# A change to a kernel

A Trainium2 kernel in raw Bass. Each change is traced through the code before it is run; then its result is given, and at the end why.

## The inputs

From the reference program:

~~~python
kernel_name = 'mk_xattn_ffn_d1_seqx_r2_d8b2bf'
~~~

The reference program's inputs, by name, type and shape:

~~~text
x: float32 [8, 512, 512]
ctx_1024: float32 [8, 512, 512]
L0_xattn_Wq: float32 [512, 512]
L0_xattn_bq: float32 [512]
L0_xattn_Wk: float32 [512, 512]
L0_xattn_bk: float32 [512]
L0_xattn_Wv: float32 [512, 512]
L0_xattn_bv: float32 [512]
L0_xattn_Wo: float32 [512, 512]
L0_xattn_bo: float32 [512]
L0_ffn_w1: float32 [2048, 512]
L0_ffn_b1: float32 [2048]
L0_ffn_w2: float32 [512, 2048]
L0_ffn_b2: float32 [512]
~~~

## The kernel

This version passes the check below. Parts that the changes do not touch are left out, as marked.

~~~python
import math
from contextlib import ExitStack
import concourse.bass as bass
from concourse import mybir
ALU = mybir.AluOpType
ACT = mybir.ActivationFunctionType
AX = mybir.AxisListType
F32, F32R, BF16 = mybir.dt.float32, mybir.dt.float32r, mybir.dt.bfloat16
I32, U8, I8 = mybir.dt.int32, mybir.dt.uint8, mybir.dt.int8
BYTES = {F32: 4, F32R: 4, I32: 4, BF16: 2, U8: 1, I8: 1}
P = 128
HALF = 64
HEADS = 16
LN_EPS = 1e-5
Q_EPS = 1e-8
FAR = 1e30
LARGE = 3e38
class Count:
    def __init__(self, sem):
        self.sem, self.before, self.inside, self.turns = sem, 0, 0, 0
    def loop(self, i, first, each):
        self.each, self.first = each, first
        self.before, self.inside, self.turns = self.before + self.inside - first * each, 0, i * each
    def end(self, trips):
        assert self.inside == self.each, (self.inside, self.each)
        self.before, self.inside, self.turns = self.before + self.each * (self.first + trips), 0, 0
    def link(self, eng, instruction):
        instruction.then_inc(self.sem, 1)
        self.inside += 1
        eng.wait_ge(self.sem, self.turns + (self.before + self.inside))
def build(nc, x, ctx_in, wq, bq, wk, bk, wv, bv, wo, bo, w1, b1, w2, b2, out):
    B, S, D = x.shape
    F = w1.shape[0]
    DK = D // HEADS
    KT = D // P
    HG = P // DK
    TT = S // P
    FT = F // P
    NT = B * TT
    UN = KT * TT
    SCALE = 1.0 / math.sqrt(DK)
# ... lines 42 to 58 left out
    def w1_table(*slots):
        return {(W1_FROM + g + u // UN, u % UN): 4 * g + i for g in range(FT // 4) for i, u in enumerate(slots)}
# ... lines 61 to 64 left out
    def main_uses(b, u):
        return ((fill_first if b == 0 else fill_back).get(u, []) + (fill_last if b == B - 1 else fill if b > 0 or u > 0 else {}).get(u, [])
                + ([] if b == B - 1 else fill_next.get(u, []))
                + ([("T", w1_turn_at[b, u])] if (b, u) in w1_turn_at else []))
    def small_uses(b, u):
        return [] if b == B - 1 else fill_small.get(u, []) + (small_first.get(u, []) if b == 0 else [])
    def batch_uses(b):
        return [use for u in range(UN) for use in small_uses(b, u) + main_uses(b, u)]
    def is_back(u, use):
        return use in fill_back.get(u, [])
    def is_next(u, use):
        return use in fill_next.get(u, []) + fill_small.get(u, [])
    ends = [("o", TT - 1)]
    ALL, SPLIT, GROUPS, OTHERS = "WCXKQkqVvOo", "WCX", "KQkq", "WCXVvOo"
    RING = 2
    HALVES = (range(HG // 2), range(HG // 2, HG))
# ... lines 81 to 84 left out
    def count(uses, kinds):
        return len([use for use in uses if use[0][0] in kinds])
    def number(kinds, b, use):
        return len([1 for _, (kind, _) in ring_uses[:ring_number[b, use]] if kind[0] in kinds])
    BEFORE_GROUPS = count(before_loop, GROUPS)
    BEFORE_OTHERS = count(before_loop, OTHERS)
    ALL_OTHERS = len([1 for _, (kind, _) in ring_uses if kind[0] in OTHERS])
    def ring_place(b, use):
        return (ring_number[b, use] - len(before_loop)) % RING
    with ExitStack() as stack:
        def sem(name):
            return stack.enter_context(nc.semaphore(name))
        start = (nc.sbuf_base + 31) // 32 * 32
        at = [start]
        def sb(name, shape, dt, where=None):
            size = (math.prod(shape[1:]) * BYTES[dt] + 31) // 32 * 32
            here = at[0] if where is None else where
            if where is None:
                at[0] += size
            return nc.alloc_sbuf_tensor_at(name, shape, dt, offset=here)
# ... lines 105 to 116 left out
        W, WT_at = {}, {}
# ... lines 118 to 154 left out
        w_nat = {n: sb(f"w_nat_{n}", [P, KT, D], F32, where)
                 for n, where in (("k", spare_at), ("q", attn_at), ("v", attn_at + KT * D * 4), ("o", spare_at + KT * D * 4))}
        w1T = sb("w1T", [P, KT, F], BF16, spare_at)
        w2_nat = sb("w2_nat", [P, KT, F], F32, xT_at)
        w2T = sb("w2T", [P, FT, D], BF16, WT_at["q"])
        x1_in_at = spare_at + FT * D * 2
        x1_in = sb("x1_in", [P, TT, D], F32, x1_in_at)
# ... lines 162 to 194 left out
        QT = FT // 4
        GROUP = [3, 2, 3, 2]
        STAY = [sum(4 - g for g in GROUP[:q]) for q in range(QT)]
        STAYS = FT - sum(GROUP)
# ... lines 199 to 203 left out
        HQ = 8
# ... lines 205 to 216 left out
        ORDER = [B - 1] + list(range(B - 1))
        banks = stack.enter_context(nc.psum_tensor("banks", [P, 8, 512], F32))
        score_bank = [banks[:, h, :] for h in range(HG)]
        turn_bank = banks[:, 4, :]
        value_bank = banks[:, 5, 0:P]
        work_bank = [banks[:, i, :] for i in (6, 7)]
        early_bank = [banks[:, i, :] for i in (6, 7, 4, 5)]
        banks_67 = [banks[:, i, :] for i in (6, 7)]
        banks_45 = [banks[:, i, :] for i in (4, 5)]
        def x_bank(number):
            return (banks_67 + banks_45)[number] if number < TT else banks_67[number % 2]
        def sum_bank(k, t):
            return banks[:, k % 2 * TT + t, :]
        LAST_TILES = 5
        W2_PARTS, W2_AHEAD = KT * FT // 4, 4
        h_dram = nc.dram_tensor("h_groups", (B - 1, FT // 4, P, max(GROUP), S), F32, kind="Internal").ap()
        x1_dram = nc.dram_tensor("x1_rows", (NT, P, D), F32, kind="Internal").ap()
# ... lines 234 to 277 left out
        hmax_all = sem("hmax_all")
        w1_int8, w1_bf16, w1_turned, w1_placed = (sem(f"w1_{n}") for n in ("int8", "bf16", "turned", "placed"))
        x_int8, x_bf16, x_turned, x_placed = (sem(f"x_{n}") for n in ("int8", "bf16", "turned", "placed"))
        w2_bf16, w2_turned, w2_placed = (sem(f"w2_{n}") for n in ("bf16", "turned", "placed"))
# ... lines 282 to 303 left out
            def load_wrapping(dst, b, signal):
                sp.dma_start(dst[0:HALF], x_rows(b, S - HALF, HALF)).then_inc(signal, 16)
                sp.dma_start(dst[HALF:P], x_rows(b, 0, HALF)).then_inc(signal, 16)
            def x_rows(b, first, n):
                return x[bass.ds(b, 1), first:first + n, :].rearrange("b r d -> (b r) d")
            def c_rows(b, t):
                return ctx_in[bass.ds(b, 1), t * P:(t + 1) * P, :].rearrange("b r d -> (b r) d")
            def load_x(b):
                load_wrapping(x_nat[:, 0, :], b, x_in)
                sp.dma_start(x_nat[:, 1:TT, :],
                             x[bass.ds(b, 1), HALF:S - HALF, :].rearrange("b (t p) d -> p (b t) d", p=P)
                             ).then_inc(x_in, 16)
            def load_c(b):
                sp.dma_start(c_nat[:, :, :], ctx_in[bass.ds(b, 1), :, :].rearrange("b (t p) d -> p (b t) d", p=P)
                             ).then_inc(c_in, 16)
            def load_res(b, t):
                if t == 0:
                    load_wrapping(res[:, 0, :], b, res_in[0])
                else:
                    sp.dma_start(res[:, t, :], x_rows(b, t * P - HALF, P)).then_inc(res_in[t], 16)
            def store_x1(b, t):
                sp.wait_ge(x1_ready, b * TT + (t + 1))
                sp.dma_start(x1_dram[bass.ds(b * TT + t, 1), :, :].rearrange("n p d -> p (n d)"),
                             res[:, t, :]).then_inc(x1_out[t], 16)
# ... lines 328 to 340 left out
            def load_w1(g):
                sp.dma_start(w1_nat[:, :, :],
                             w1[4 * g * P:(4 * g + 4) * P, :].rearrange("(m p) d -> p m d", p=P)).then_inc(w1_in, 16)
            def load_w2_rows(m):
                if m > 0:
                    sp.wait_ge(w2_halves, 2 * m)
                sp.dma_start(w2_rows[:, :], w2[m * P:(m + 1) * P, :]).then_inc(w2_rows_in, 16)
            def load_x1(i, t):
                sp.dma_start(x1_in[:, t, :], x1_dram[bass.ds(i * TT + t, 1), :, :].rearrange("n p d -> p (n d)")
                             ).then_inc(x1_back[t], 16)
# ... lines 351 to 399 left out
            def load_res2(k, t):
                n = ORDER[k]
                sp.dma_start(x1_res[:, k % 2, t, :], x1_dram[n * TT + t, :, :]).then_inc(x1_res_in[k % 2][t], 16)
            def load_back(k, q):
                n, g = ORDER[k], (k - 1) % 2
                sp.wait_ge(h_out[q], 16 * (n + 1))
                sp.dma_start(back[g][q][:, :, :], h_dram[n, q, :, 0:GROUP[q], :]).then_inc(h_back[g][q], 16)
            def store_y(k, t):
                n = ORDER[k]
                sp.wait_ge(y_ready, k * TT + (t + 1))
                if t == 0:
                    sp.dma_start(out[n, S - HALF:S, :], y_out[0:HALF, 0, :]).then_inc(y_stored[0], 16)
                    sp.dma_start(out[n, 0:HALF, :], y_out[HALF:P, 0, :]).then_inc(y_stored[0], 16)
                else:
                    sp.dma_start(out[n, t * P - HALF:(t + 1) * P - HALF, :], y_out[:, t, :]).then_inc(y_stored[t], 16)
# ... lines 415 to 433 left out
        def _(pool):
# ... lines 435 to 446 left out
                                              fill=0.0, base=0, pattern=[[-1, P]], channel_multiplier=1))
            own.link(pool, pool.affine_select(out=outside[HALF:P, :], in_=outside[HALF:P, :], compare_op=ALU.is_ge,
                                              fill=0.0, base=-HALF, pattern=[[1, P]], channel_multiplier=-1))
            own.link(pool, pool.memset(sides_T[:, :, :], 1.0))
            own.link(pool, pool.affine_select(out=sides_T[:, 0, :], in_=sides_T[:, 0, :], compare_op=ALU.is_ge,
                                              fill=0.0, base=0, pattern=[[-1, P]], channel_multiplier=1))
            own.link(pool, pool.affine_select(out=sides_T[:, 1, :], in_=sides_T[:, 1, :], compare_op=ALU.is_gt,
                                              fill=0.0, base=0, pattern=[[1, P]], channel_multiplier=-1))
            pool.memset(far[:, :], FAR).then_inc(masks_ready, 1)
            def add_bias(b, t):
                pool.wait_ge(res_in[t], b * 32 + 32 if t == 0 else b * 16 + 16)
                pool.tensor_tensor(res[:, t, :], res[:, t, :], bo_row[:, :], ALU.add).then_inc(res_biased, 1)
            def newton(b, part, ready=None):
                y, t = rs_y[:, :].bitcast(F32), rs_t[:, :]
                if part == 0:
                    pool.wait_ge(x_vars, b + 1)
                for n in range(2):
                    own.link(pool, pool.tensor_tensor(t, y, y, ALU.mult))
                    own.link(pool, pool.tensor_tensor(t, t, rs_mh[:, :], ALU.mult))
                    own.link(pool, pool.tensor_tensor(t, t, three_halves[:, :], ALU.add))
                    last = pool.tensor_tensor(y, y, t, ALU.mult)
                    if ready is None or n == 0:
                        own.link(pool, last)
                    else:
                        last.then_inc(ready, 1)
            def x_norm(t):
                y = rs_y[:, :].bitcast(F32)
                own.link(pool, pool.tensor_tensor(x_nat[:, t, :], x_nat[:, t, :],
                                                  mean_var[:, t, 0:1].to_broadcast([P, D]), ALU.subtract))
                pool.tensor_tensor(x_nat[:, t, :], x_nat[:, t, :], y[:, t:t + 1].to_broadcast([P, D]), ALU.mult
                                   ).then_inc(x_normed, 1)
            def second_side(b, u):
                pool.wait_ge(pT_ready, b * UN + (u + 1))
                pool.tensor_tensor(pT[:, 2, :].rearrange("p (h q) -> p h q", h=HG),
                                   pT[:, 0, :].rearrange("p (h q) -> p h q", h=HG),
                                   sides_T[:, 1, :].unsqueeze(1).to_broadcast([P, HG, P]), ALU.mult).then_inc(pT_second, 1)
            def normalise(b, u):
                r = u % 4
                if u % 2 == 0:
                    pool.wait_ge(recip_ready, b * UN // 2 + (u // 2 + 1))
                pool.tensor_tensor(probs[:, r, :, :], probs[:, r, :, :],
                                   recip[:, r, :].unsqueeze(2).to_broadcast([P, HG, P]), ALU.mult
                                   ).then_inc(probs_ready, 1)
            def batch(b, first, last):
                for u in range(UN):
                    if u % 2 == 1:
                        second_side(b, u)
                    if u + 1 < UN:
                        normalise(b, u + 1)
                    elif not last:
                        normalise(b + 1, 0)
                    if u % 2 == 0:
                        second_side(b, u)
                    if not last:
                        if u in (5, 6):
                            newton(b + 1, u - 5)
                        if 7 <= u < 7 + TT:
                            x_norm(u - 7)
                    if UN - TT <= u:
                        add_bias(b, u - (UN - TT))
            newton(0, 0)
            newton(0, 1, roots_ready)
            normalise(0, 0)
            pool.wait_ge(bo_in, 16)
            batch(0, True, False)
            for b in range(1, B - 1):
                batch(b, False, False)
            batch(B - 1, False, True)
            pool.wait_ge(xmax_ready, 1)
            pool.partition_all_reduce(g_xall, g_xmax, P, bass.bass_isa.ReduceOp.max).then_inc(xmax_all, 1)
            pool.wait_ge(hmax_ready, 1)
            pool.partition_all_reduce(g_hall, g_hmax, P, bass.bass_isa.ReduceOp.max).then_inc(hmax_all, 1)
            pool.wait_ge(hq_ready, B * FT)
            for t in (2, 3):
                pool.wait_ge(x1_res_in[(B - 1) % 2][t], (B - 1) // 2 * 16 + 16)
                pool.tensor_tensor(x1_res[:, (B - 1) % 2, t, :], x1_res[:, (B - 1) % 2, t, :], b2_row[:, :], ALU.add
                                   ).then_inc(last_res_ready, 1)
        @block.tensor
        def _(pe):
            def three(bank, lhs, rhs, steps, ready, wait_for_last=None):
                n = 0
                for s in steps:
                    if wait_for_last is not None and s == steps[-1]:
                        wait_for_last()
                    (lh, ll), (rh, rl) = lhs(s), rhs(s)
                    for a, c in ((lh, rh), (lh, rl), (ll, rh)):
                        mm = pe.matmul(bank, a, c, start=(n == 0), stop=(n == 3 * len(steps) - 1))
                        n += 1
                mm.then_inc(ready, 1)
            def pair(two, *index):
                return tuple(part[index] for part in two)
            every = slice(None)
            def cut(i, n=P):
                return slice(i * n, (i + 1) * n)
            def emptied(i):
                b, use = ring_uses[i]
                kinds, signal = ((GROUPS, groups_done) if use[0] in GROUPS else ("T", w1_placed) if use[0] == "T"
                                 else (OTHERS, work_done))
                pe.wait_ge(signal, number(kinds, b, use) + 1)
            def emptied_early(n):
                use = before_loop[n]
                kinds, signal = (GROUPS, groups_done) if use[0] in GROUPS else (OTHERS, work_done)
                pe.wait_ge(signal, count(before_loop[:n], kinds) + 1)
            def work(use, bank, b, parity, seen):
                kind, i = use
                if kind[0] == "W":
                    if i == 0:
                        pe.wait_ge(w_in[kind[1]], 16)
                    for m in range(KT):
                        tr = pe.transpose(bank[:, cut(m)], w_nat[kind[1]][:, m, cut(i)], ident[:, :])
                    tr.then_inc(work_ready, 1)
                elif kind in "CX":
                    if kind == "X":
                        pe.wait_ge(x_normed, b * TT + (i + 1))
                    else:
                        pe.wait_ge(c_in, b * 16 + 16)
                    for k in range(KT):
                        src = c_nat[:, i, cut(k)] if kind == "C" else x_nat[:, i, cut(k)]
                        tr = pe.transpose(bank[:, cut(k)], src, ident[:, :])
                    tr.then_inc(work_ready, 1)
                elif kind in GROUPS:
                    src = cT if kind in "Kk" else xT
                    if i == 0:
                        seen([("C" if kind == "K" else "X", TT - 1), ("W" + kind.lower(), KT - 1)])
                    three(bank, lambda k: pair(W[kind.lower()], every, k, cut(i)),
                          lambda k: pair(src, every, k, every), range(KT), work_ready)
                elif kind in "Vv":
                    seen([("C", i), ("Wv", KT - 1)])
                    three(bank, lambda k: pair(cT, every, k, cut(i)),
                          lambda k: pair(W["v"], every, k, every), range(KT), work_ready)
                elif kind == "T":
                    pe.wait_ge(w1_bf16, i + 1)
                    for k in range(KT):
                        tr = pe.transpose(bank.bitcast(BF16)[:, cut(k)], w1_b[:, cut(k)], ident_b[:, :])
                    tr.then_inc(w1_turned, 1)
                else:
                    three(bank, lambda c: pair(aT, every, c, cut(i)),
                          lambda c: pair(W["o"], every, c, every), range(KT), work_ready,
                          lambda: pe.wait_ge(attn_lo, b * UN + (UN - TT + i + 1)))
            def scores(b, p):
                c, j = divmod(2 * p, TT)
                if j == 0:
                    if c >= 2:
                        pe.wait_ge(groups_done, number(GROUPS, b, ("Q", c)) + 1)
                    elif b == 0 and c == 1:
                        pe.wait_ge(groups_done, number(GROUPS, b, ("q", c)) + 1)
                    elif b == 0:
                        pe.wait_ge(groups_done, BEFORE_GROUPS)
                    else:
                        pe.wait_ge(groups_done, number(GROUPS, b - 1, ("Q", c)) + 1)
                if not (isinstance(b, int) and b == 0 and p == 0):
                    pe.wait_ge(exps_ready, b * UN // 2 + p)
                for n in range(2):
                    for h in range(HG):
                        rows = slice(h * DK, (h + 1) * DK)
                        k, o = k_group[rows, c % 2, :], score_bank[h][:, n * 2 * P:(n + 1) * 2 * P]
                        if j + n == 0:
                            k = k.rearrange("p (a n) -> p a n", a=TT)[:, ::1 - TT, :]
                            o = o.rearrange("p (a k) -> p a k", a=2)
                        else:
                            k = k[:, (j + n - 1) * P:(j + n + 1) * P]
                        mm = pe.matmul(o, q_group[rows, c % 2, cut(j + n)], k, start=True, stop=True,
                                       tile_position=(h * DK, 0))
                mm.then_inc(scores_ready, 1)
            def turn_probs(b, u):
                pe.wait_ge(probs_ready, b * UN + (u + 1))
                if not (isinstance(b, int) and b == 0 and u == 0):
                    pe.wait_ge(pT_first, b * UN + u)
                for h in range(HG):
                    tr = pe.transpose(turn_bank[:, cut(h)], probs[:, u % 4, h, :], ident[:, :])
                tr.then_inc(turned_ready, 1)
            def values(b, u, parity):
                c, j = divmod(u, TT)
                if isinstance(b, int) and b == 0:
                    if u in (0, 2):
                        pe.wait_ge(work_done, number(OTHERS, 0, ("v", 3 - u // 2)) + 1)
                elif u == 0:
                    pe.wait_ge(work_done, number(OTHERS, b - 1, ("V", TT - 1)) + 1)
                if not (isinstance(b, int) and b == 0 and u == 0):
                    pe.wait_ge(attn_lo, b * UN + u)
                for i, t, signal in ((0, (j - 1) % TT, pT_first), (1, j, pT_second)):
                    pe.wait_ge(signal, b * UN + (u + 1))
                    for h in range(HG):
                        first = c * P + h * DK
                        mm = pe.matmul(value_bank[h * DK:(h + 1) * DK, :], vN[:, parity, t, first:first + DK],
                                       pT[:, 1 + i, cut(h)], start=(i == 0), stop=(i == 1), tile_position=(0, h * DK))
                mm.then_inc(values_ready, 1)
            def turn_tile(src, place, bank, number, widened, turned):
                pe.wait_ge(widened, number + 1)
                for k in range(4):
                    tr = pe.transpose(bank.bitcast(BF16)[:, cut(k)], src[:, place, cut(k)], ident_b[:, :])
                tr.then_inc(turned, 1)
            def turn_x(number):
                if number >= TT:
                    pe.wait_ge(x_placed, number - 1)
                turn_tile(xqb, number % TT, x_bank(number), number, x_bf16, x_turned)
            def turn_w2(number):
                if number >= 2:
                    pe.wait_ge(w2_placed, number - 1)
                turn_tile(wb, number % 2, banks_45[number % 2], number, w2_bf16, w2_turned)
            def idle_products(n, bank):
                for _ in range(n):
                    pe.matmul(bank, W["o"][0][:, 0, 0:P], W["o"][0][:, 1, :], start=True, stop=True)
            def seen_before(uses):
                pe.wait_ge(work_done, max(count(before_loop[:before_loop.index(v)], OTHERS) for v in uses) + 1)
            pe.wait_ge(ident_ready, 1)
            for n, use in enumerate(before_loop):
                if n >= 4:
                    emptied_early(n - 4)
                work(use, early_bank[n % 4], 0, 0, seen_before)
                if use == ("Wv", KT - 1):
                    scores(0, 0)
            pe.wait_ge(work_done, BEFORE_OTHERS)
            pe.wait_ge(groups_done, BEFORE_GROUPS)
            def batch(b, parity, first, last):
                def seen(uses):
                    pe.wait_ge(work_done, number(OTHERS, b, uses[0]) + 1)
                def fill_work(u, use):
                    i = ring_number[b, use]
                    if i >= len(before_loop) + RING:
                        emptied(i - RING)
                    shift = -1 if is_back(u, use) else 1 if is_next(u, use) else 0
                    work(use, work_bank[ring_place(b, use)], b + shift,
                         (parity + shift) % 2, (lambda uses: None) if use[0] == "v" else seen)
                for u in range(UN):
                    if u % 2 == 0:
                        if u + 2 < UN:
                            scores(b, u // 2 + 1)
                        elif not last:
                            scores(b + 1, 0)
                    turn_probs(b, u)
                    if last and not main_uses(b, u):
                        n = min(ring_number[b, use] for v in range(u, UN) for use in main_uses(b, v))
                        emptied(n - RING)
                        idle_products(6, work_bank[(n - len(before_loop)) % RING])
                    for use in small_uses(b, u) + main_uses(b, u):
                        fill_work(u, use)
                    values(b, u, parity)
            batch(0, 0, True, False)
            for b in range(1, B - 1):
                batch(b, b % 2, False, False)
            batch(B - 1, 1, False, True)
            for use in ends:
                emptied(ring_number[B, use] - RING)
                work(use, work_bank[ring_place(B, use)], B - 1, 1, None)
            for n in range(W2_AHEAD):
                turn_w2(n)
                idle_products(4 if n < W2_AHEAD - 1 else 14, banks[:, 0, :])
            pe.wait_ge(work_done, ALL_OTHERS)
            pe.wait_ge(w2_placed, W2_AHEAD)
            for t in range(TT):
                turn_x(t)
            pe.wait_ge(w1_placed, FT)
            def first_product(n):
                pe.wait_ge(x_placed, n * TT + TT)
                for f in range(FT):
                    if n * FT + f >= 4:
                        pe.wait_ge(acc1_taken, n * FT + (f - 3))
                    for k in range(KT):
                        mm = pe.matmul(banks[:, f % 4, :], w1T[:, k, cut(f)], xqT[:, k, cut(n % 2, S)],
                                       start=(k == 0), stop=(k == KT - 1))
                    mm.then_inc(acc1_ready, 1)
                    if f % 4 == 2 and n < B - 1:
                        turn_x(n * TT + (TT + f // 4))
                    if f % 4 == 3 and W2_AHEAD + n * FT // 4 < W2_PARTS:
                        turn_w2(W2_AHEAD + n * FT // 4 + f // 4)
            for n in range(B):
                first_product(n)
            pe.wait_ge(w2_placed, W2_PARTS)
            def turn_row(i):
                pe.wait_ge(wide_ready, i + 1)
                for m in range(KT):
                    tr = pe.transpose(banks[:, 4 + i, cut(m)], wide[:, m, :], ident[:, :])
                tr.then_inc(row_turned, 1)
            turn_row(0)
            pe.wait_ge(acc1_taken, B * FT)
            for k in range(B):
                if k == 1:
                    pe.wait_ge(rows_ready, 2)
                if k >= 2:
                    pe.wait_ge(scaled_ready, (k - 1) * TT)
                for f in range(FT if k < B - 1 else FT - LAST_TILES):
                    pe.wait_ge(hq_ready, k * FT + (f + 1))
                    for t in range(TT):
                        mm = pe.matmul(sum_bank(k, t), hq[:, (k * FT + f) % HQ, cut(t)], w2T[:, f, :],
                                       start=(f == 0), stop=(f == FT - 1))
                    mm.then_inc(hq_used, 1)
                    if k == 0 and f == 9:
                        turn_row(1)
            for t in range(TT):
                for f in range(FT - LAST_TILES, FT):
                    if t == 0:
                        pe.wait_ge(hq_ready, (B - 1) * FT + (f + 1))
                    mm = pe.matmul(sum_bank(B - 1, t), hq[:, ((B - 1) * FT + f) % HQ, cut(t)], w2T[:, f, :],
                                   start=False, stop=(f == FT - 1))
                mm.then_inc(sums_closed, 1)
        @block.scalar
        def _(act):
            def hi_part(dst, src, bias=None, scale=1.0):
                return act.activation(dst, src, ACT.Identity, bias=0.0 if bias is None else bias, scale=scale)
            def place_of(use, two):
                kind, i = use
                return {"X": xT, "C": cT}[kind][two][:, :, i * P:(i + 1) * P]
            def take_hi(use, ready, bank):
                kind, i = use
                act.wait_ge(work_ready, ready + 1)
                if kind[0] == "W":
                    hi_part(W[kind[1]][0][:, i, :], bank, scale=-SCALE if kind == "Wq" else 1.0).then_inc(work_hi, 1)
                else:
                    hi_part(place_of(use, 0), bank.rearrange("p (k n) -> p k n", k=KT)).then_inc(work_hi, 1)
            def take_group(use, ready, bank, scores_done=None):
                kind, i = use
                group, bias = (k_group, bk_c) if kind in "Kk" else (q_group, bq_s)
                act.wait_ge(work_ready, ready + 1)
                if scores_done is not None and scores_done > 0:
                    act.wait_ge(scores_ready, scores_done)
                act.activation(group[:, i % 2, :], bank, ACT.Identity, bias=bias[:, i:i + 1]).then_inc(groups_done, 1)
            def exps(b, p, heads):
                if heads[0] == 0 and not (isinstance(b, int) and b == 0 and p < 2):
                    act.wait_ge(turned_ready, b * UN + (2 * p - 2))
                for h in heads:
                    act.wait_ge(max_ready, b * UN * HG // 2 + (p * HG + h + 1))
                    for n in range(2):
                        r = (2 * p + n) % 4
                        last = act.activation(probs[:, r, h, :], score_bank[h][:, n * 2 * P:n * 2 * P + P], ACT.Exp,
                                              scale=-1.0, bias=neg_max[:, r, h:h + 1], accum_out=row_sum[:, r, h:h + 1])
                if heads[-1] == HG - 1:
                    last.then_inc(exps_ready, 1)
            def take_turned(b, u):
                if not (isinstance(b, int) and b == 0 and u == 0):
                    act.wait_ge(values_ready, b * UN + u)
                act.wait_ge(turned_ready, b * UN + (u + 1))
                act.copy(pT[:, 0, :], turn_bank).then_inc(pT_ready, 1)
            def attn_high(b, u):
                c, j = divmod(u, TT)
                act.wait_ge(values_ready, b * UN + (u + 1))
                hi_part(aT[0][:, c, j * P:(j + 1) * P], value_bank).then_inc(attn_hi, 1)
            def to_bf16(dst, src, number, ring, rounded, widened, turned):
                act.wait_ge(rounded, number + 1)
                if number >= ring:
                    act.wait_ge(turned, number + 1 - ring)
                act.copy(dst[:, number % ring, :], src[:, number % ring, :]).then_inc(widened, 1)
            def w1_widen(n):
                act.wait_ge(w1_int8, n + 1)
                if n > 0:
                    act.wait_ge(w1_turned, n)
                act.copy(w1_b[:, :], w1_8[:, :]).then_inc(w1_bf16, 1)
            def w1_place(n, bank):
                act.wait_ge(w1_turned, n + 1)
                act.copy(w1T[:, :, n * P:(n + 1) * P],
                         bank.bitcast(BF16)[:, 0:4 * P].rearrange("p (k n) -> p k n", k=4)).then_inc(w1_placed, 1)
            def x_place(i, t):
                act.wait_ge(x_turned, i * TT + (t + 1))
                act.copy(xqT[:, :, i % 2 * S + t * P:i % 2 * S + (t + 1) * P],
                         x_bank(i * TT + t).bitcast(BF16)[:, 0:4 * P].rearrange("p (k n) -> p k n", k=4)
                         ).then_inc(x_placed, 1)
            for n, use in enumerate(before_loop):
                if use == ("K", 0):
                    act.wait_ge(small_in, 32)
                if use == ("Q", 0):
                    act.wait_ge(bq_scaled, 1)
                if use[0][0] in SPLIT:
                    take_hi(use, n, early_bank[n % 4])
                elif use[0] in GROUPS:
                    take_group(use, n, early_bank[n % 4])
                if use == ("V", 0):
                    exps(0, 0, range(HG))
            def batch(b, first, last):
                for u in range(UN):
                    take_turned(b, u)
                    for use in small_uses(b, u):
                        take_hi(use, number(ALL, b, use), work_bank[ring_place(b, use)])
                    after = (b, u // 2 + 1) if u + 2 < UN else None if last else (b + 1, 0)
                    if after:
                        exps(*after, HALVES[u % 2])
                    for use in main_uses(b, u):
                        if use[0] in GROUPS:
                            c = use[1] + (KT if is_next(u, use) else 0)
                            take_group(use, number(ALL, b, use), work_bank[ring_place(b, use)],
                                       b * UN // 2 + 2 * (c - 1))
                        if use[0] == "T":
                            w1_place(use[1], work_bank[ring_place(b, use)])
                    if (b, u) in w1_widen_at:
                        w1_widen(w1_widen_at[b, u])
                    attn_high(b, u)
            batch(0, True, False)
            for b in range(1, B - 1):
                batch(b, False, False)
            batch(B - 1, False, True)
            own = Count(act_own)
            act.wait_ge(w2_in, 16)
            act.wait_ge(w2_steps, 1)
            def w2_round(n):
                m, g = divmod(n, FT // 4)
                own.link(act, act.activation(w8[:, n % 2, :], w2_nat[:, m, g * 512:(g + 1) * 512], ACT.Identity,
                                             scale=inv_w2[:, m:m + 1]))
                if n >= 2:
                    act.wait_ge(w2_turned, n - 1)
                act.copy(wb[:, n % 2, :], w8[:, n % 2, :]).then_inc(w2_bf16, 1)
            def w2_place(n):
                m, g = divmod(n, FT // 4)
                act.wait_ge(w2_turned, n + 1)
                act.copy(w2T[:, 4 * g:4 * g + 4, m * P:(m + 1) * P],
                         banks_45[n % 2].bitcast(BF16)[:, 0:4 * P].rearrange("p (k n) -> p k n", k=4)
                         ).then_inc(w2_placed, 1)
            for n in range(W2_AHEAD):
                w2_round(n)
                if n > 0:
                    w2_place(n - 1)
            w2_place(W2_AHEAD - 1)
            for t in range(TT):
                to_bf16(xqb, xq8, t, TT, x_int8, x_bf16, x_turned)
                if t % 2 == 1:
                    x_place(0, t - 1)
            def first_pass(n):
                for t in range(TT):
                    part = W2_AHEAD + n * FT // 4 + t
                    if n < B - 1:
                        to_bf16(xqb, xq8, n * TT + (TT + t), TT, x_int8, x_bf16, x_turned)
                    if part < W2_PARTS:
                        w2_round(part)
                    if n < B - 1:
                        x_place(n + 1, t)
                    if part < W2_PARTS:
                        w2_place(part)
            for n in range(B):
                first_pass(n)
            act.wait_ge(h_steps, 1)
            def hidden(k):
                for f in range(FT):
                    q, i = divmod(f, 4)
                    stay = 4 - GROUP[q]
                    if i < stay:
                        tile = kept[ORDER[k] * STAYS + STAY[q] + i][:, :]
                    elif k == 0:
                        tile = ring[q][:, i - stay, :]
                    else:
                        tile = back[(k - 1) % 2][q][:, i - stay, :]
                        if i == stay:
                            act.wait_ge(h_back[(k - 1) % 2][q], 16 * ((k - 1) // 2 + 1))
                    if k * FT + f >= 4:
                        act.wait_ge(hq_ready, k * FT + (f - 3))
                    act.activation(h8[:, f % 4, :], tile, ACT.Relu, bias=h_bias[:, f:f + 1],
                                   scale=h_scale[:, f:f + 1]).then_inc(h8_ready, 1)
            for k in range(B):
                hidden(k)
        @block.vector
        def _(dve):
            own = Count(dve_own)
            def link(instruction):
                own.link(dve, instruction)
            def carry_waits(site):
                dve.memset(spare[:, site:site + 1], 0.0)
            def as_f32(ap):
                return ap.bitcast(F32)
            def lo_part(dst, src, hi, bias=None):
                if bias is None:
                    return dve.tensor_tensor(dst, src, as_f32(hi), ALU.subtract)
                return dve.scalar_tensor_tensor(out=dst, in0=src, scalar=bias, in1=as_f32(hi),
                                                op0=ALU.add, op1=ALU.subtract)
            def root_guess(v, y, mh):
                dve.tensor_scalar(y, v.bitcast(I32), -0.5, 1597463007.0, ALU.mult, ALU.add)
                return dve.tensor_scalar(mh, v, -0.5, None, ALU.mult)
            def inverse_root(v, y, mh, t):
                link(root_guess(v, y, mh))
                yf = y.bitcast(F32)
                for _ in range(4):
                    link(dve.tensor_tensor(t, yf, yf, ALU.mult))
                    link(dve.tensor_tensor(t, t, mh, ALU.mult))
                    link(dve.scalar_tensor_tensor(out=yf, in0=t, scalar=1.5, in1=yf, op0=ALU.add, op1=ALU.mult))
            def x_stats(b, t):
                if t == 0:
                    dve.wait_ge(x_in, b * 48 + 48)
                last = dve.bn_stats(stats6[:, t, :], x_nat[:, t, :])
                if t < TT - 1:
                    return
# ... lines 923 to 930 left out
                root_guess(rs_v[:, :], rs_y[:, :], rs_mh[:, :]).then_inc(x_vars, 1)
            def take(use, number_hi, ready, bank, b, parity):
                kind, i = use
                if kind[0] in SPLIT:
# ... lines 935 to 937 left out
                if kind == "Wq":
                    hi = W["q"][0][:, i, :]
                    dve.scalar_tensor_tensor(out=W["q"][1][:, i, :], in0=bank, scalar=-SCALE, in1=as_f32(hi),
                                             op0=ALU.mult, op1=ALU.subtract).then_inc(work_done, 1)
                elif kind[0] == "W":
                    lo_part(W[kind[1]][1][:, i, :], bank, W[kind[1]][0][:, i, :]).then_inc(work_done, 1)
                elif kind in "CX":
                    two = {"X": xT, "C": cT}[kind]
                    cols = slice(i * P, (i + 1) * P)
                    lo_part(two[1][:, :, cols], bank.rearrange("p (k n) -> p k n", k=KT), two[0][:, :, cols]
                            ).then_inc(work_done, 1)
                elif kind in "Vv":
                    dve.tensor_tensor(vN[:, parity, i, :], bank, bv_row[:, :], ALU.add).then_inc(work_done, 1)
                else:
                    dve.wait_ge(res_biased, b * TT + (i + 1))
                    carry_waits(1 + UN + 2 * i)
                    tile = res[:, i, :]
                    dve.tensor_tensor_reduce(tile, bank, tile, 1.0, -LARGE, ALU.add, ALU.max,
                                             res_max[:, i:i + 1]).then_inc(work_done, 1)
            def row_stats(i, done):
                dve.wait_ge(work_done, done + 1)
                link(dve.bn_stats(res_stats[:, i, :], res[:, i, :]))
                carry_waits(2 + UN + 2 * i)
                dve.bn_aggr(res_mv[:, i, :], res_stats[:, i, :]).then_inc(x1_ready, 1)
# ... lines 962 to 982 left out
            def reciprocal(b, p):
                r = 2 * p % 4
                dve.wait_ge(exps_ready, b * UN // 2 + (p + 1))
                dve.reciprocal(recip[:, r:r + 2, :], row_sum[:, r:r + 2, :]).then_inc(recip_ready, 1)
            def first_side(b, u):
                dve.wait_ge(pT_ready, b * UN + (u + 1))
                dve.tensor_tensor(pT[:, 1, :].rearrange("p (h q) -> p h q", h=HG),
                                  turn_bank.rearrange("p (h q) -> p h q", h=HG),
                                  sides_T[:, 0, :].unsqueeze(1).to_broadcast([P, HG, P]), ALU.mult).then_inc(pT_first, 1)
            def attn_low(b, u):
                c, j = divmod(u, TT)
                cols = slice(j * P, (j + 1) * P)
                dve.wait_ge(attn_hi, b * UN + (u + 1))
                lo_part(aT[1][:, c, cols], value_bank, aT[0][:, c, cols]).then_inc(attn_lo, 1)
            def w2_half(m, i):
                dve.wait_ge(w2_rows_in, 16 * (m + 1))
                dve.tensor_reduce(am2_halves[:, m, i:i + 1], w2_rows[:, i * (F // 2):(i + 1) * (F // 2)], AX.X, ALU.max,
                                  apply_absolute_value=True).then_inc(w2_halves, 1)
            def w2_scales():
                dve.wait_ge(w2_halves, 2 * KT)
                link(dve.tensor_reduce(am2[:, :], am2_halves[:, :, :], AX.X, ALU.max))
                link(dve.tensor_scalar(s_w2[:, :], am2[:, :], Q_EPS, 1.0 / 127.0, ALU.max, ALU.mult))
                dve.reciprocal(inv_w2[:, :], s_w2[:, :]).then_inc(w2_steps, 1)
            def w1_stats(n):
                two = slice(n, n + 2)
                dve.wait_ge(w1_in, 16 * (n // 4 + 1))
                link(dve.tensor_reduce(am1[:, two], w1_nat[:, n % 4:n % 4 + 2, :], AX.X, ALU.max, apply_absolute_value=True))
                link(dve.tensor_scalar(s_w1[:, two], am1[:, two], Q_EPS, 1.0 / 127.0, ALU.max, ALU.mult))
                link(dve.reciprocal(inv_w1[:, two], s_w1[:, two]))
            def w1_round(n):
                if n > 0:
                    dve.wait_ge(w1_bf16, n)
                dve.tensor_scalar(w1_8[:, :], w1_nat[:, n % 4, :], inv_w1[:, n:n + 1], None, ALU.mult).then_inc(w1_int8, 1)
# ... lines 1016 to 1035 left out
            def keep_stats(b):
                dve.wait_ge(x1_ready, b * TT + TT)
                dve.tensor_copy(x1_max[:, bass.ds(b * TT, TT)], res_max[:, :])
                link(dve.tensor_copy(x1_mean_var[:, bass.ds(b * TT, TT), :], res_mv[:, :, :]))
            stats_slots = {0: [0], 2: [1], 5: [2], 6: [3]}
            def batch(b, parity, first, last):
                def take_from(u, use):
                    shift = -1 if is_back(u, use) else 1 if is_next(u, use) else 0
                    take(use, number(SPLIT, b, use), number(ALL, b, use), work_bank[ring_place(b, use)],
                         b + shift, (parity + shift) % 2)
                for u in range(UN):
# ... lines 1047 to 1077 left out
                    if u == 12 and not first:
                        keep_stats(b - 1)
            batch(0, 0, True, False)
            for b in range(1, B - 1):
                batch(b, b % 2, False, False)
            batch(B - 1, 1, False, True)
            attn_low(B - 1, UN - 1)
            row_stats(TT - 2, number(OTHERS, B - 1, ("o", TT - 2)))
# ... lines 1086 to 1099 left out
            def x_round(i, t):
                dve.wait_ge(x1_back[t], i * 16 + 16)
                if i > 0:
                    dve.wait_ge(x_bf16, i * TT + (t + 1 - TT))
                col = i * TT + t
                dve.tensor_scalar(xq8[:, t, :], x1_in[:, t, :], x1_mean_var[:, bass.ds(col, 1), 0],
                                  n_a[:, bass.ds(col, 1)], ALU.subtract, ALU.mult).then_inc(x_int8, 1)
# ... lines 1107 to 1112 left out
            def first_product(n):
                for f in range(FT):
                    q, i = divmod(f, 4)
                    if i == 0 and n < B - 1:
                        x_round(n + 1, q)
                    stay, waits = 4 - GROUP[q], True
                    if i < stay:
                        m = n * STAYS + STAY[q] + i
                        tile = kept[m][:, :]
                        if res_at <= kept_places[m] < res_at + TT * D * 4:
                            dve.wait_ge(x1_out[(kept_places[m] - res_at) // (D * 4)], B * 16)
                        elif n == W2_FREE and f == 0:
                            dve.wait_ge(w2_turned, W2_PARTS)
                        else:
                            waits = False
                    else:
                        tile = ring[q][:, i - stay, :]
                        waits = i == stay and n > 0
                        if waits:
                            dve.wait_ge(h_out[q], 16 * n)
                    dve.wait_ge(acc1_ready, n * FT + (f + 1))
                    if waits:
                        carry_waits(f)
                    dve.tensor_tensor_reduce(tile, banks[:, f % 4, :], zero[:, :].to_broadcast([P, S]), 1.0, -LARGE,
                                             ALU.add, ALU.max, acc_max[:, f, n:n + 1]).then_inc(acc1_taken, 1)
            dve.memset(zero[:, :], 0.0).then_inc(zero_ready, 1)
            dve.wait_ge(zero_ready, 1)
            def round_bias(dst, b_, s_, n):
                ra, rb, rc = rnd_a[:, 0:n], rnd_b[:, 0:n], rnd_c[:, 0:n]
                big, magic = float(1 << 22), 1.5 * float(1 << 23)
                link(dve.reciprocal(ra, s_))
                link(dve.tensor_tensor(ra, b_, ra, ALU.mult))
                link(dve.tensor_scalar(rb, ra, big, -big, ALU.min, ALU.max))
                link(dve.tensor_tensor(ra, ra, rb, ALU.subtract))
                link(dve.tensor_scalar(rc, rb, magic, None, ALU.add))
                link(dve.tensor_scalar(rc, rc, magic, None, ALU.subtract))
                link(dve.tensor_tensor(ra, ra, rc, ALU.add))
                link(dve.tensor_tensor(dst, ra, s_, ALU.mult))
# ... lines 1151 to 1168 left out
            def round_b2():
                link(dve.tensor_scalar(scale2_c[:, :], s_w2[:, :], s_h, None, ALU.mult))
                round_bias(b2_c[:, :], b2_c[:, :], scale2_c[:, :], KT)
                dve.wait_ge(row_turned, 1)
                dve.tensor_copy(wide[:, :, :], b2_c[:, :].unsqueeze(2).to_broadcast([P, KT, P])).then_inc(wide_ready, 1)
            def scale_row():
                dve.tensor_scalar(scale2_row[:, :], banks[:, 4, :], s_h, None, ALU.mult).then_inc(rows_ready, 1)
            def b2_to_row():
                dve.wait_ge(row_turned, 2)
                dve.tensor_copy(b2_row[:, :], banks[:, 5, :]).then_inc(rows_ready, 1)
            def hidden(k, f):
                dve.wait_ge(h8_ready, k * FT + (f + 1))
                if k * FT + f >= HQ:
                    dve.wait_ge(hq_used, k * FT + (f + 1 - HQ))
                dve.tensor_copy(hq[:, (k * FT + f) % HQ, :], h8[:, f % 4, :]).then_inc(hq_ready, 1)
            def scaled(k, t):
                if k < B - 1:
                    dve.wait_ge(hq_used, k * FT + FT)
                else:
                    dve.wait_ge(sums_closed, t + 1)
                if k > 0:
                    dve.wait_ge(y_stored[t], k * (32 if t == 0 else 16))
                dve.tensor_tensor(y_out[:, t, :], sum_bank(k, t), scale2_row[:, :], ALU.mult).then_inc(scaled_ready, 1)
            def add_b2(k, t):
                dve.wait_ge(x1_res_in[k % 2][t], k // 2 * 16 + 16)
                dve.tensor_tensor(x1_res[:, k % 2, t, :], x1_res[:, k % 2, t, :], b2_row[:, :], ALU.add
                                  ).then_inc(res2_ready, 1)
            def row_out(k, t):
                dve.wait_ge(scaled_ready, k * TT + (t + 1))
                if k == B - 1 and t >= 2:
                    dve.wait_ge(last_res_ready, t - 1)
                else:
                    dve.wait_ge(res2_ready, k * TT + (t + 1))
                dve.tensor_tensor(y_out[:, t, :], y_out[:, t, :], x1_res[:, k % 2, t, :], ALU.add).then_inc(y_ready, 1)
# ... lines 1203 to 1224 left out
INPUTS = ["x", "ctx_1024", "L0_xattn_Wq", "L0_xattn_bq", "L0_xattn_Wk", "L0_xattn_bk", "L0_xattn_Wv", "L0_xattn_bv",
          "L0_xattn_Wo", "L0_xattn_bo", "L0_ffn_w1", "L0_ffn_b1", "L0_ffn_w2", "L0_ffn_b2"]
def kernel(**inputs):
# ... lines 1228 to 1232 left out
    for name in INPUTS:
        a = np.ascontiguousarray(inputs[name])
        arrays[f"in_{name}"] = a
        args.append(nc.dram_tensor(f"in_{name}", a.shape, mybir.dt.from_np(a.dtype), kind="ExternalInput").ap())
    args.append(nc.dram_tensor("out_0", inputs["x"].shape, F32, kind="ExternalOutput").ap())
# ... lines 1238 to 1241 left out
~~~

## The check

Each version is built for the chip and then run in the instruction-level simulator with its race detector on. The run must end, and the outputs must be finite and agree with the reference within bounds. A version can fail by a data race, a semaphore race, a deadlock, NaN or inf, wrong values, a read of memory that it has not written, or a refusal by the build. The simulator fills memory that was never written with NaN and refuses most reads of bytes that still belong to an earlier tile. The race detector takes semaphore waits and drains, with what follows from them, as order. Queue order serves between TensorE's matmuls and transposes, except in the row-tile case below; on another engine it does not order a compute instruction's write after an earlier compute instruction's read, whatever the distance. It also counts as data races, when nothing orders them, two engines on one PSUM bank and 32-partition quadrant, reads included; two matmuls from different row tiles of one tiling mode into one bank and quadrant; and two Pool instructions in which different Q7 cores both read or both write the same 16 partitions, the cores being counted from each operand's start partition. A wait on an engine's compute instruction covers its earlier compute instructions. Most reads of SBUF or PSUM bytes last written under another tensor's name are refused, padding included.

## Change 1, to the kernel above

~~~diff
--- before.py
+++ after.py
@@ -644,9 +644,9 @@
                 if number >= 2:
                     pe.wait_ge(w2_placed, number - 1)
                 turn_tile(wb, number % 2, banks_45[number % 2], number, w2_bf16, w2_turned)
-            def idle_products(n, bank):
+            def idle_products(n, bank, rows=W["o"][0]):
                 for _ in range(n):
-                    pe.matmul(bank, W["o"][0][:, 0, 0:P], W["o"][0][:, 1, :], start=True, stop=True)
+                    pe.matmul(bank, rows[:, 0, 0:P], rows[:, 1, 0:512], start=True, stop=True)
             def seen_before(uses):
                 pe.wait_ge(work_done, max(count(before_loop[:before_loop.index(v)], OTHERS) for v in uses) + 1)
             pe.wait_ge(ident_ready, 1)
@@ -694,9 +694,11 @@
                 idle_products(4 if n < W2_AHEAD - 1 else 14, banks[:, 0, :])
             pe.wait_ge(work_done, ALL_OTHERS)
             pe.wait_ge(w2_placed, W2_AHEAD)
+            pe.wait_ge(w1_placed, FT)
             for t in range(TT):
                 turn_x(t)
-            pe.wait_ge(w1_placed, FT)
+                if t % 2 == 1:
+                    idle_products(3, banks[:, 0, :], w1T)
             def first_product(n):
                 pe.wait_ge(x_placed, n * TT + TT)
                 for f in range(FT):
@@ -719,6 +721,7 @@
                     tr = pe.transpose(banks[:, 4 + i, cut(m)], wide[:, m, :], ident[:, :])
                 tr.then_inc(row_turned, 1)
             turn_row(0)
+            idle_products(14, banks[:, 6, :], w2T)
             pe.wait_ge(acc1_taken, B * FT)
             for k in range(B):
                 if k == 1:
~~~

### Trace

1. Hunks in order.
   - Hunk 1: `idle_products` gains `rows=W["o"][0]`. Its operands become `rows[:, 0, 0:P]` and `rows[:, 1, 0:512]`.
   - Hunk 2: `pe.wait_ge(w1_placed, FT)` moves above the `turn_x` loop. After t=1 and t=3, three idle products write bank 0 from `w1T`.
   - Hunk 3: after `turn_row(0)`, fourteen idle products write bank 6 from `w2T`.

2. Sizes. `HG` score banks and `early_bank` indexed mod 4 fit four. `GROUP` has four entries, so QT=4 and FT=16, hence F=2048. `sum_bank` uses `k % 2 * TT + t` in eight banks, and `x_bank` has four early banks, so TT=4. `turn_tile` turns four 128-blocks, so KT=4 and D=512.

3. Does the default operand change the old calls? For `W["o"][0]`, `rows[:, 1, 0:512]` is the same 512 columns as `[:, 1, :]`. The default is evaluated when the PE body is traced. `W` is created earlier, outside the block, and this body already indexed `W["o"]`. The old two calls are identical.

4. Are the new operands legal? `w1T` is `[P, KT, F]` BF16: stationary 128 columns, moving 512 of 2048. `w2T` is `[P, FT, D]` BF16: row 0, columns 0:128, and row 1, columns 0:512. Both operands of each product are bf16 on 128 partitions, and the output is 512 fp32, one 2 KiB bank. The Trainium skill's PSUM page limits a matmul output to one bank, which this meets exactly. The same tensors already feed `first_product` and the sum loop.

5. Can the moved wait hang? The increments come from `w1_place(...).then_inc(w1_placed, 1)`, which ACT reaches inside its `batch`. The matching turns are PE's `work(("T", i))`, reached only through `main_uses`, inside PE's `batch`. The ACT batches precede `for n in range(W2_AHEAD): w2_round(n)`, and PE has just passed `pe.wait_ge(w2_placed, W2_AHEAD)`, which needs those w2 steps. So ACT has already issued all sixteen placements when PE arrives, and none depends on `turn_x`. The wait cannot close a cycle.

6. Is `w1T` written before the new read? Columns 0:512 for k=0 and k=1 come from `w1_place(0)` to `w1_place(3)`. The wait for 16, now ahead of the loop, orders them all. Left at its old place the wait would not have covered the reads; the moved line closes it.
   Could something overwrite `w1T` there? `x1_in` begins at `spare_at + FT*D*2` = spare_at+16384, and `w1T` takes KT*F*2 = 16384 bytes, so it ends exactly there. `first_product` reads these same bytes afterwards under the same name, so they must stay intact.

7. Is bank 0 free at t=1 and t=3? The turns write banks 6, 7, 4, 5. The last score readers are ACT exps and the DVE maxima feeding them; `probs_ready` and the final `values` lie behind them. The earlier `idle_products(..., banks[:, 0, :])` already wrote bank 0 after that point, and nothing signals a reader of it since. The next use is f=0 of `first_product(0)`, `start=True`, on PE itself; full-height matmuls keep queue order, with no differing row tile. DVE reads bank 0 only after `acc1_ready` reaches 1, which follows.

8. Is `w2T` complete for hunk 3? W2_PARTS = 4*16//4 = 16. Just above `turn_row` stands `pe.wait_ge(w2_placed, W2_PARTS)`. The read rows 0 and 1 need g=0, m=0..3, parts 0, 4, 8 and 12, all covered.

9. Is bank 6 free then? ACT's `x_place` reads bank 6 for numbers 0, 4, 6, ..., up to B*TT-2. Could the last such read still be running? `first_product(B-1)` begins with `pe.wait_ge(x_placed, (B-1)*TT + TT)`, i.e. every placement, so the answer is no. Older readers of bank 6 as a work bank are covered by `work_done, ALL_OTHERS` and `w1_placed, FT`. Its w2 counterpart uses banks 4 and 5 only.
   DVE meanwhile drains `banks[:, f % 4, :]`, banks 0 to 3, and `scale_row` reads bank 4, neither being bank 6. All PE writers are printed, and none other fills bank 6 before `sum_bank(1, 2)`, whose f=0 product has `start=True` and follows on PE.

10. Do the extra products disturb signals? `idle_products` increments nothing and sits after `tr.then_inc(row_turned, 1)`, so `wide_ready` and `row_turned` counts keep their values. `acc1_taken` is waited on afterwards as before. The parts of DVE left out cannot read fresh data from banks 0 or 6 that PE has not printed.

11. Weighing: no fault was found. The riskiest new access is the bank 6 write after `turn_row(0)`, against ACT's `x_place` reads; `pe.wait_ge(x_placed, n * TT + TT)` at n=B-1 closes it. The early `w1T` read is closed by the moved wait. The results are overwritten unread, so values should not change. The forecast is a pass.

Verdict before the run: it passes the check (chance of passing: 95 in 100).

### Result

The version passed the check. It also gave the right result on a Trainium2 chip.

## Why change 1 passed

A near version failed with a data race:

~~~text
RaceCondition: Single-core race (core 0)
READ(WoT_hi_68) without proper synchronization with prior op WRITE(xqT_148) which is Activation instruction #959, but this READ is only synchronized with Activation instructions through #958.
Prior Instruction I-10312 : ACT TensorCopy wait:S[x_turned]>=1 out=[dt.bfloat16@xqT_148_set:[[4096, 128], [1024, 4], [1, 128]]] in=[dt.bfloat16@banks_set+6144:[[8192, 128], [1, 512]]]  update:S[x_placed]++1
[cut]
~~~

From that version to this one:

~~~diff
--- before.py
+++ after.py
@@ -647,5 +647,5 @@
             def idle_products(n, bank, rows=W["o"][0]):
                 for _ in range(n):
-                    pe.matmul(bank, rows[:, 0, 0:P], rows[:, 1, :], start=True, stop=True)
+                    pe.matmul(bank, rows[:, 0, 0:P], rows[:, 1, 0:512], start=True, stop=True)
             def seen_before(uses):
                 pe.wait_ge(work_done, max(count(before_loop[:before_loop.index(v)], OTHERS) for v in uses) + 1)
@@ -695,9 +695,9 @@
             pe.wait_ge(work_done, ALL_OTHERS)
             pe.wait_ge(w2_placed, W2_AHEAD)
+            pe.wait_ge(w1_placed, FT)
             for t in range(TT):
                 turn_x(t)
                 if t % 2 == 1:
-                    idle_products(3, banks[:, 0, :])
-            pe.wait_ge(w1_placed, FT)
+                    idle_products(3, banks[:, 0, :], w1T)
             def first_product(n):
                 pe.wait_ge(x_placed, n * TT + TT)
~~~

The easiest place to break is the operand read by the idle products inside the `turn_x` loop. In the near version they read the default `W["o"][0]`. The message shows that `WoT_hi` shares bytes with `xqT`, although the lines that place them are left out.

ACT runs `to_bf16` for t=0, `to_bf16` for t=1, then `x_place(0, 0)`. At t=1 PE has waited only for `x_bf16` to reach 2, likely #958 in the message. The write #959, an ACT copy from bank 6 waiting on `x_turned` >= 1, is that first placement. Nothing ordered PE's read after it.

The passing version reads `w1T` there. `pe.wait_ge(w1_placed, FT)`, now above the loop, covers all 16 placements. The cut `rows[:, 1, 0:512]` keeps the product at 512 columns, where `w1T` has F=2048.

The older calls on `W["o"][0]` stay safe: they precede `turn_x(0)` on PE, and ACT's first `xqT` write waits for `x_turned`. The deciding rule, from the checker as the message applies it, is that a wait covers an engine's instructions only up to the one waited on.

For bank 6, `pe.wait_ge(x_placed, n * TT + TT)` at n=B-1 orders the fourteen later products after ACT's reads.

The trace in hindsight. The forecast was right. Step 6 names the right operand: all sixteen `w1T` placements are complete before the read, and `first_product` needs those bytes later. Steps 8 and 9 close the `w2T` and bank 6 accesses; 16 parts, and parts 0, 4, 8, 12, recount correctly. Steps 6 and 11 are false where they say that the moved wait closes the early `w1T` read. ACT issues every `w1_place` before its first `w2_place`, and a wait on an engine's compute instruction covers its earlier compute instructions, so `pe.wait_ge(w2_placed, W2_AHEAD)`, which stood above the loop already, orders the read. The moved line is harmless but not needed for that order; the change of operand removes the race. The trace did not consider that `W["o"][0]` shares bytes with `xqT`, the hazard that `w1T` avoids; those placement lines are left out. Steps 7 and 10 lean on left-out DVE lines for bank 0 readers, and step 5 on unprinted `w1_turn_at`; the run settles those doubts for this version.

To carry over. When filler matmuls are added between waits, check the bytes they read as well as the bank they write: their operand must be fully placed by a wait already passed, and no other engine may be reusing its memory at that point.
